# Router matmuls and logits evacuation moved later in the attention group, with the head waits split into a helper

A Trainium2 kernel in raw Bass, reviewed for correctness before it was run.

## The reference

~~~python
import numpy as np
import jax
import jax.numpy as jnp
def _softmax(x, axis=-1):
    return jax.nn.softmax(x, axis=axis)
def _gelu(x):
    return jax.nn.gelu(x, approximate=True)
def _silu(x):
    return jax.nn.silu(x)
def _sigmoid(x):
    return jax.nn.sigmoid(x)
def _layernorm(x, axis=-1, eps=1e-05):
    m = jnp.mean(x, axis=axis, keepdims=True)
    v = jnp.var(x, axis=axis, keepdims=True)
    return (x - m) / jnp.sqrt(v + eps)
def _scatter_add(tgt, idx, src, axis=0):
    return tgt.at[idx].add(src)
def _segment_sum(src, seg, n):
    return jax.ops.segment_sum(src, seg, n)
kernel_name = 'mk_vit_tower_postln_d1_tok_img768_r4_d5e3ba'
def setup_inputs(seed: int=0):
    np.random.seed(seed)
    _w = jnp.asarray
    def _rec_inputs():
        import jax
        import jax.numpy as jnp
        _rk = jax.random.key(seed)
        x = -0.000356955 + 1 * jax.random.normal(jax.random.fold_in(_rk, 1), (64, 3, 96, 96), jnp.float32)
        return x
    x = _rec_inputs()
    def _L0_tok_setup():
        import jax, jax.numpy as jnp
        import numpy as np
        IMAGE_SIZE = 224
        PATCH = 16
        HIDDEN = 192
        C = 3
        key = jax.random.key(seed)
        k1, k2, k3 = jax.random.split(key, 3)
        img = jax.random.normal(k1, (128, C, IMAGE_SIZE, IMAGE_SIZE), dtype=jnp.float32)
        d_in = C * PATCH * PATCH
        bound = 1.0 / np.sqrt(d_in)
        W = jax.random.uniform(k2, (HIDDEN, d_in), jnp.float32, -bound, bound)
        b = jax.random.uniform(k3, (HIDDEN,), jnp.float32, -bound, bound)
        return {'img': img, 'W': W, 'b': b}
    _L0_tok_all = _L0_tok_setup()
    _L0_tok_in = {k: v for k, v in _L0_tok_all.items() if k in ('W', 'b')}
    del _L0_tok_all
    def _L0_attn_setup():
        import jax, jax.numpy as jnp
        import numpy as np
        B, N, C, H = (4, 512, 192, 12)
        D = C // H
        SCALE = D ** (-0.5)
        key = jax.random.key(seed)
        k1, k2, k3 = jax.random.split(key, 3)
        x = jax.random.normal(k1, (B, N, C), dtype=jnp.float32)
        w_qkv = jax.random.normal(k2, (C, 3 * C), dtype=jnp.float32) * 0.02
        w_proj = jax.random.normal(k3, (C, C), dtype=jnp.float32) * 0.02
        b_proj = jnp.zeros((C,), dtype=jnp.float32)
        temperature = jnp.ones((H, 1, 1), dtype=jnp.float32) * 0.5
        return {'x': x, 'w_qkv': w_qkv, 'w_proj': w_proj, 'b_proj': b_proj, 'temperature': temperature}
    _L0_attn_all = _L0_attn_setup()
    _L0_attn_in = {k: v for k, v in _L0_attn_all.items() if k in ('w_qkv', 'w_proj', 'b_proj', 'temperature')}
    del _L0_attn_all
    def _L0_ffn_setup():
        import jax, jax.numpy as jnp
        import numpy as np
        D = 192
        I = 768
        E = 8
        K = 2
        LIMIT = 10.0
        VOCAB = 8192
        def _expert(xf, W1, W2, W3):
            gate = jnp.minimum(xf @ W1, LIMIT)
            up = jnp.clip(xf @ W3, -LIMIT, LIMIT)
            return jax.nn.silu(gate) * up @ W2
        key = jax.random.key(seed)
        ks = jax.random.split(key, 10)
        s = 0.02
        return {'x': jax.random.normal(ks[0], (1, 512, D), dtype=jnp.float32), 'input_ids': jax.random.randint(ks[1], (1, 512), 0, VOCAB, dtype=jnp.int64), 'gate_w': jax.random.normal(ks[2], (D, E), dtype=jnp.float32) * s, 'gate_bias': jnp.zeros((E,), dtype=jnp.float32), 'w1': jax.random.normal(ks[3], (E, D, I), dtype=jnp.float32) * s, 'w2': jax.random.normal(ks[4], (E, I, D), dtype=jnp.float32) * s, 'w3': jax.random.normal(ks[5], (E, D, I), dtype=jnp.float32) * s, 'w1s': jax.random.normal(ks[6], (D, I), dtype=jnp.float32) * s, 'w2s': jax.random.normal(ks[7], (I, D), dtype=jnp.float32) * s, 'w3s': jax.random.normal(ks[8], (D, I), dtype=jnp.float32) * s}
    _L0_ffn_all = _L0_ffn_setup()
    _L0_ffn_in = {k: v for k, v in _L0_ffn_all.items() if k in ('input_ids', 'gate_w', 'gate_bias', 'w1', 'w2', 'w3', 'w1s', 'w2s', 'w3s')}
    del _L0_ffn_all
    return {'x': x, 'L0_tok_W': _L0_tok_in['W'], 'L0_tok_b': _L0_tok_in['b'], 'L0_attn_w_qkv': _L0_attn_in['w_qkv'], 'L0_attn_w_proj': _L0_attn_in['w_proj'], 'L0_attn_b_proj': _L0_attn_in['b_proj'], 'L0_attn_temperature': _L0_attn_in['temperature'], 'L0_ffn_input_ids': _L0_ffn_in['input_ids'], 'L0_ffn_gate_w': _L0_ffn_in['gate_w'], 'L0_ffn_gate_bias': _L0_ffn_in['gate_bias'], 'L0_ffn_w1': _L0_ffn_in['w1'], 'L0_ffn_w2': _L0_ffn_in['w2'], 'L0_ffn_w3': _L0_ffn_in['w3'], 'L0_ffn_w1s': _L0_ffn_in['w1s'], 'L0_ffn_w2s': _L0_ffn_in['w2s'], 'L0_ffn_w3s': _L0_ffn_in['w3s']}
def reference(x, L0_tok_W, L0_tok_b, L0_attn_w_qkv, L0_attn_w_proj, L0_attn_b_proj, L0_attn_temperature, L0_ffn_input_ids, L0_ffn_gate_w, L0_ffn_gate_bias, L0_ffn_w1, L0_ffn_w2, L0_ffn_w3, L0_ffn_w1s, L0_ffn_w2s, L0_ffn_w3s):
    import jax
    import jax.numpy as jnp
    def _L0_tok_ref(img, W, b):
        import jax, jax.numpy as jnp
        import numpy as np
        IMAGE_SIZE = 224
        PATCH = 16
        HIDDEN = 192
        C = 3
        B, Cc, H, Wd = img.shape
        hp, wp = (H // PATCH, W // PATCH if False else Wd // PATCH)
        hp = H // PATCH
        x = img.reshape(B, Cc, hp, PATCH, wp, PATCH)
        x = x.transpose(0, 2, 4, 1, 3, 5)
        x = x.reshape(B, hp * wp, Cc * PATCH * PATCH)
        return jnp.einsum('bld,hd->blh', x, W) + b
    def _L0_attn_ref(x, w_qkv, w_proj, b_proj, temperature):
        import jax, jax.numpy as jnp
        import numpy as np
        B, N, C, H = (4, 512, 192, 12)
        D = C // H
        SCALE = D ** (-0.5)
        b, n, c = x.shape
        h, d = (H, c // H)
        qkv = (x @ w_qkv).reshape(b, n, 3, h, d)
        q, k, v = jnp.moveaxis(qkv, 2, 0)
        q = q.transpose(0, 2, 1, 3)
        k = k.transpose(0, 2, 1, 3)
        v = v.transpose(0, 2, 1, 3)
        attn = jnp.einsum('bhnd,bhmd->bhnm', q, k) * SCALE
        eye = jnp.eye(n, dtype=attn.dtype)
        attn = attn * (1.0 - temperature[None] * eye)
        attn = jax.nn.softmax(attn, axis=-1)
        out = jnp.einsum('bhnm,bhmd->bhnd', attn, v)
        out = out.transpose(0, 2, 1, 3).reshape(b, n, c)
        return out @ w_proj + b_proj
    def _L0_ffn_ref(x, input_ids, gate_w, gate_bias, w1, w2, w3, w1s, w2s, w3s):
        import jax, jax.numpy as jnp
        import numpy as np
        D = 192
        I = 768
        E = 8
        K = 2
        LIMIT = 10.0
        VOCAB = 8192
        def _expert(xf, W1, W2, W3):
            gate = jnp.minimum(xf @ W1, LIMIT)
            up = jnp.clip(xf @ W3, -LIMIT, LIMIT)
            return jax.nn.silu(gate) * up @ W2
        B, T, _ = x.shape
        flat = x.reshape(-1, D)
        N = flat.shape[0]
        scores = jnp.sqrt(jax.nn.softplus(flat @ gate_w))
        routed_scores = scores + gate_bias
        _, indices = jax.lax.top_k(routed_scores, K)
        weights = jnp.take_along_axis(scores, indices, axis=1)
        weights = weights / jnp.clip(weights.sum(axis=-1, keepdims=True), 1e-06)
        combine = jnp.zeros((N, E), dtype=weights.dtype)
        combine = combine.at[jnp.arange(N)[:, None], indices].add(weights)
        y = _expert(flat, w1s, w2s, w3s)
        gate_h = jnp.minimum(jnp.einsum('td,edi->eti', flat, w1), LIMIT)
        up_h = jnp.clip(jnp.einsum('td,edi->eti', flat, w3), -LIMIT, LIMIT)
        h = jax.nn.silu(gate_h) * up_h
        out_e = jnp.einsum('eti,eid->etd', h, w2)
        routed = jnp.einsum('etd,te->td', out_e, combine)
        return (y + routed).reshape(B, T, D)
    h = _L0_tok_ref(x, L0_tok_W, L0_tok_b)
    h = _layernorm(h + _L0_attn_ref(h, L0_attn_w_qkv, L0_attn_w_proj, L0_attn_b_proj, L0_attn_temperature), axis=-1)
    h = _layernorm(h + _L0_ffn_ref(h, L0_ffn_input_ids, L0_ffn_gate_w, L0_ffn_gate_bias, L0_ffn_w1, L0_ffn_w2, L0_ffn_w3, L0_ffn_w1s, L0_ffn_w2s, L0_ffn_w3s), axis=-1)
    return h
_drawn_inputs = setup_inputs
def setup_inputs(seed=0):
    import zlib
    import numpy as np
    out = dict(_drawn_inputs(seed))
    spreads = {'L0_attn_b_proj': (0.0, 0.1),
     'L0_attn_temperature': (0.5, 0.6),
     'L0_ffn_gate_bias': (0.0, 0.51)}
    factors = {'L0_attn_w_qkv': 4.354,
     'L0_attn_w_proj': 4.45,
     'L0_ffn_gate_w': 5.397,
     'L0_ffn_w1': 3.711,
     'L0_ffn_w2': 3.677,
     'L0_ffn_w3': 3.674,
     'L0_ffn_w1s': 3.535,
     'L0_ffn_w2s': 3.529,
     'L0_ffn_w3s': 3.521}
    for name, (base, spread) in spreads.items():
        noise = np.random.default_rng([zlib.crc32(name.encode()), seed]).standard_normal(out[name].shape)
        drawn = base * np.exp(spread * noise) if base else spread * noise
        out[name] = jnp.asarray(drawn.astype(out[name].dtype))
    for name, factor in factors.items():
        out[name] = (out[name] * factor).astype(out[name].dtype)
    return out
~~~

## The kernel before

This version passed the check below.

Parts that the change does not touch are left out, as marked.

~~~python
from contextlib import ExitStack
import numpy as np
import concourse.bass as bass
from concourse import mybir
ALU = mybir.AluOpType
ACT = mybir.ActivationFunctionType
AX = mybir.AxisListType
F32 = mybir.dt.float32
F16 = mybir.dt.float16
I32 = mybir.dt.int32
IMAGES, CHAN, SIDE, PATCH = 64, 3, 96, 16
GRID = SIDE // PATCH
N = GRID * GRID
TOKENS = IMAGES * N
D_IN = CHAN * PATCH * PATCH
C = 192
KI = D_IN // 128
HC = C // 2
HEADS, HD = 12, 16
HH = 3
TRIPLES = HEADS // HH
RT = 64 + HH * HD
ROWS = HH * N
G = 8
GT = G * N
GROUPS = IMAGES // G
TM = 96
GTILES = GT // TM
E, I = 8, 768
IC = I // 128
XT = 128
SHT = TOKENS // XT
RTILES = (2 * TOKENS + E * (XT - 1)) // XT
ALLT = SHT + RTILES
SH1 = 12
SCALE = HD ** -0.5
EPS = 1e-5
LIMIT = 10.0
SILU_LIMIT = LIMIT / (1.0 + float(np.exp(-LIMIT)))
BIG = 1e30
C1 = 128
C2 = C - C1
UPW = 2 * I
DNW = IC * C
STW = 2 * UPW + DNW
TAIL, MAIN, DOWN = 0, UPW, 2 * UPW
MAIN_LO, DOWN_LO = STW, STW + UPW
WF = STW + UPW + DNW
XS = 1024.0
HS = 256.0
WS = 2.0 ** 14
SILU_S, CLIP_HI, CLIP_LO, H_S, Y_S = range(5)
NSC = 5
ROUTE_G = 20
ROUTE_GS = 9
# ... lines 56 to 61 left out
PAR, PAR_W = _columns([
    ("wtok", KI * C), ("wq", 2 * 2 * RT), ("wk", 2 * 2 * RT), ("wv", 2 * C), ("wproj", 2 * C),
    ("btok", 2), ("bproj", 2), ("wgate", 2 * E), ("temp", TRIPLES), ("gbias", E)])
CON, CON_W = _columns([
    ("ident", 128), ("before", XT), ("eye", N), ("qmask", HH), ("omask", HH), ("rank8", E),
    ("steps", SHT), ("tileno", RTILES), ("upto", E * E), ("below", E * E)])
def build_program(nc, xT, params, consts, w_all, out, xbuf, dbuf, ybuf, rbuf):
    ctx = ExitStack()
    def sb(name, shape, dt=F32):
        return ctx.enter_context(nc.sbuf_tensor(name, shape, dt))
    def sem(name):
        return ctx.enter_context(nc.semaphore(name))
    with ctx:
# ... lines 75 to 100 left out
        A_SIZES = [("xin", (128, KI, GT)), ("hT", (HC, 2, G, 64)), ("qblk", (RT, 2, G, ROWS)), ("kT", (RT, 2, GT)),
# ... lines 102 to 107 left out
        B_FROM = sum(int(np.prod(dict(A_SIZES)[n][1:])) for n in ("xin", "hT", "qblk", "kT", "h0b"))
# ... lines 109 to 115 left out
        A = {}
# ... lines 117 to 125 left out
        S, PT = [A["S0"], A["S1"]], [A["PT0"], A["PT1"]]
# ... lines 127 to 142 left out
        FS = STW // (2 * C)
        fin = view(stage[:, 0:FS * 2 * C], (FS, 2, C))
        SE = SHT * E
# ... lines 146 to 151 left out
        bank = [ctx.enter_context(nc.psum_tensor(f"bank{i}", [128, 512], F32)) for i in range(8)]
# ... lines 153 to 197 left out
        s_lg = sem("logits_done")
        s_lgr = sem("logits_ready")
        s_ntemp = sem("temperature_mask")
        s_st = sem("stats_ready")
# ... lines 202 to 265 left out
        ZPART = RTILES // (GROUPS - 2)
        BATCHES = [(0, 6), (6, 12), (12, 18)]
        EMBED_AFTER = (2, 5, 8, 11, 13, 15)
        COUNT_AT = 3
        WEIGHTS_AT = COUNT_AT + 2
        STRAIGHT = SH1
        COMBINE_LAG = 3
        block = ctx.enter_context(nc.Block())
        @block.sync
        def _(sp):
# ... lines 276 to 318 left out
            group(0, choice=False)
            with sp.Fori(1, GROUPS - 2) as g:
                group(g)
            group(GROUPS - 2, load=False)
            def load_x(buf, row, b):
                sp.dma_start(xt[:, b, 0:C], buf[bass.ds(row, XT), :]).then_inc(s_xl[b], 16)
                sp.dma_start(xt[:, b, C:2 * C1], buf[bass.ds(row, XT), C1:C]).then_inc(s_xl[b], 16)
            sp.wait_ge(s_tok, 2 * GROUPS)
            sp.wait_ge(s_h1o, 16 * (GROUPS - 1))
            load_x(xbuf, 0, 0)
            load_x(xbuf, XT, 1)
            group(GROUPS - 1, load=False, store=False, choice=False, tail=False)
            def load_h1(q):
                lo, hi = BATCHES[q]
                sp.dma_start(h1[:, lo:hi, :], xbuf[lo * XT:hi * XT, :].rearrange("(k p) n -> p k n", p=XT)
                             ).then_inc(s_h1in[q], 16)
            sp.wait_ge(s_xd, 1)
            load_x(xbuf, 2 * XT, 0)
            store_group(GROUPS - 1)
            store_choice(GROUPS - 2)
            sp.wait_ge(s_xd, 2)
            load_x(xbuf, 3 * XT, 1)
            sp.wait_ge(s_wlo, 2 * GROUPS)
            load_tail(GROUPS)
            sp.wait_ge(s_h1o, 16 * GROUPS)
            sp.wait_ge(s_lgr, GROUPS)
            sp.wait_ge(s_pj, GROUPS * GTILES)
            load_h1(0)
            sp.wait_ge(s_xd, 3)
            load_x(xbuf, 4 * XT, 0)
            load_h1(1)
            sp.wait_ge(s_xd, 4)
            load_x(xbuf, 5 * XT, 1)
            load_h1(2)
            def next_x(buf, skipped, store):
                def body(n, b):
                    sp.wait_ge(s_xd, n - 1)
                    load_x(buf, (n - skipped) * XT, b)
                    if store:
                        store_y(n - 4, b)
                return body
            def store_y(i, b):
                sp.wait_ge(s_y, i + 1)
                sp.dma_start(ybuf[bass.ds((i - SH1) * XT, XT), :], yy[:, b, :]).then_inc(s_yo[b], 16)
            routed, again = (dbuf, SH1), (xbuf, RTILES)
            tiles_from(sp, 6, SH1, next_x(xbuf, 0, False))
            sp.wait_ge(s_scat, 16 * 2 * SHT)
            tiles_from(sp, SH1, SH1 + 4, next_x(*routed, False))
            tiles_from(sp, SH1 + 4, SH2, next_x(*routed, True))
            tiles_from(sp, SH2, SH2 + 4, next_x(*again, True))
            tiles_from(sp, SH2 + 4, ALLT, next_x(*again, False))
            for q, (lo, hi) in enumerate(BATCHES):
                sp.wait_ge(s_fn, q + 1)
                sp.dma_start(out[lo * XT:hi * XT, :].rearrange("(k p) n -> p k n", p=XT),
                             acc[:, lo:hi, :]).then_inc(s_fo, 16)
            sp.wait_ge(s_fo, 16 * len(BATCHES))
        @block.tensor
        def _(pe):
            def embed(g, mt):
                def wait():
                    if mt == 0:
                        pe.wait_ge(s_xin, g * 16 + 16)
                    if not first(g):
                        pe.wait_ge(s_v, g * 2)
                def chunk(c):
                    if c == 0:
                        wait()
                    m = pe.matmul(bank[mt][0:HC, 0:GT], wtok[:, c, mt * HC:(mt + 1) * HC], xin[:, c, :],
                                  start=(c == 0), stop=(c == KI - 1))
                    if c == KI - 1:
                        m.then_inc(s_tok, 1)
                return chunk
            def project(g, x):
                if x == 0:
                    pe.wait_ge(s_hT, g * 2 + 2)
                elif not first(g):
                    pe.wait_ge(s_sm, g * 2)
                w, b0 = ((wq, 0), (wk, 6))[x]
                for tp in range(2):
                    for c in range(2):
                        m = pe.matmul(bank[b0 + tp][0:RT, 0:GT], w[0:HC, c, tp, :], hT[:, c, :, 0:N],
                                      start=(c == 0), stop=(c == 1))
                    m.then_inc(s_qk, 1)
            def values(g):
                pe.wait_ge(s_q, g * 2 + 2)
                for half in range(2):
                    for pair in range(2):
                        at = half * 4 + pair * 2
                        for c in range(2):
                            st = hT[:, c, at:at + 2, :].rearrange("p r m -> p (r m)")
                            m = pe.matmul(bank[half][:, pair * C:(pair + 1) * C], st, wv[0:HC, c, :],
                                          start=(c == 0), stop=(c == 1))
                    m.then_inc(s_vd, 1)
            def scores(g, h, between=None):
                if h == 0:
                    pe.wait_ge(s_q, g * 2 + 2)
                    pe.wait_ge(s_k, g * 2 + 2)
                n = 0
                for tp in range(2):
                    for b in range(4):
                        for j in range(2):
                            im, at = h * 4 + b, (tp * 4 + b) * N
                            m = pe.matmul(bank[4 + 2 * h + j][0:ROWS, at:at + N],
                                          qblk[64 * j:64 * j + 48, tp, im, :],
                                          kT[64 * j:64 * j + 48, tp, im * N:(im + 1) * N], start=True, stop=True)
                            n += 1
                            if n == 16:
                                m.then_inc(s_S, 1)
                            if h == 0 and n == 14:
                                weights_sum(g, wtotal)
                            if between and n in EMBED_AFTER:
                                between(EMBED_AFTER.index(n))
            def probsT(g, h):
                wait_apart(pe, s_pn, g * 2 + h + 1)
                for pair in range(2):
                    for j in range(2):
                        for tp in range(2):
                            at = ((j * 2 + tp) * 2 + pair) * 2
                            src = S[h][:, at:at + 2, :].rearrange("p r m -> p (r m)")
                            m = pe.transpose(bank[2 + pair][:, (tp * 2 + j) * ROWS:(tp * 2 + j + 1) * ROWS],
                                             src, ident[0:ROWS, 0:ROWS])
                    m.then_inc(s_T, 1)
            def heads(g, h):
                pe.wait_ge(s_v, g * 2 + 2)
                if h == 1:
                    pe.wait_ge(s_oT, g * 4 + 2)
                else:
                    pe.wait_ge(s_sm, g * 2 + 1)
                wait_apart(pe, s_PT, g * 4 + 2 * h + 2)
                for r in range(2):
                    for tp in range(2):
                        for pair in range(2):
                            for j in range(2):
                                t = 2 * tp + j
                                at = (tp * 2 + pair) * ROWS
                                wide = 64 if j == 0 else 48
                                m = pe.matmul(bank[4 + r][64 * j:64 * j + wide, at:at + ROWS],
                                              vv[64 * r:64 * r + N, h * 2 + pair, t * 48:t * 48 + wide],
                                              PT[h][64 * r:64 * r + N, pair, t * ROWS:(t + 1) * ROWS],
                                              start=True, stop=True)
                    m.then_inc(s_O, 1)
            def proj(g):
                pe.wait_ge(s_oT, g * 4 + 4)
                pe.wait_ge(s_h0b, g + 1)
                for t in range(GTILES):
                    o = bank[6 + t // 2][0:TM, (t % 2) * C:(t % 2 + 1) * C]
                    for tp in range(2):
                        pe.matmul(o, oT[:, tp, t * TM:(t + 1) * TM], wproj[0:RT, tp, :],
                                  start=(tp == 0), stop=False, skip_group_check=True)
                    for c in range(2):
                        m = pe.matmul(o[:, c * HC:(c + 1) * HC], h0b[:, c, t * TM:(t + 1) * TM],
                                      ident[0:HC, 0:HC], start=False, stop=(c == 1), skip_group_check=True)
                    m.then_inc(s_pj, 1)
            def router_T(g, b0=2):
                pe.wait_ge(s_h1, g * GTILES + GTILES)
                for t in range(GTILES):
                    for c in range(2):
                        at = ((t % 2) * 2 + c) * TM
                        m = pe.transpose(bank[b0 + t // 2][0:HC, at:at + TM],
                                         h1g[:, t, c * HC:(c + 1) * HC], ident[0:TM, 0:TM])
                    if t > 0:
                        m.then_inc(s_hTd, 1)
            def router(g, b0=2):
                pe.wait_ge(s_h1T, g * 2 + 2)
                for t in range(GTILES):
                    for c in range(2):
                        m = pe.matmul(bank[b0 + 1][0:TM, 400 + t * E:400 + (t + 1) * E], h1T[:, t, c, :],
                                      wgate[0:HC, c, :], start=(c == 0), stop=(c == 1))
                m.then_inc(s_lg, 1)
            def weights_sum(e, o):
                pe.wait_ge(s_wm, e * 2 + 2)
                for part in range(2):
                    m = pe.matmul(o, ones[:, :], wsq[:, part:part + 1], start=(part == 0), stop=(part == 1),
                                  skip_group_check=True)
                m.then_inc(s_wM, 1)
            def counts(i):
                pe.wait_ge(s_both, 1)
                pe.wait_ge(s_xT, i + 2)
                o = bank[7][:, 2 * XT:2 * XT + SE + E]
                pe.matmul(o[:, 0:SE], before16[:, :], both[:, :], start=True, stop=False, skip_group_check=True)
                pe.matmul(o[:, SE:], ones16[:, :], both[:, SE - E:], start=False, stop=False, skip_group_check=True)
                for d in range(1, SHT + 1):
                    n = (SHT - d) * E if d > 1 else SE - E
                    if d > 1:
                        n += E
                    m = pe.matmul(o[:, d * E:d * E + n], ones16[:, :], both[:, 0:n], start=False, stop=(d == SHT),
                                  skip_group_check=True)
                m.then_inc(s_cnt, 1)
            def X(i, b):
                pe.wait_ge(s_xl[b], (i - b) * 16 + 32)
                if not first(i):
                    pe.wait_ge(s_xT, i)
                if isinstance(i, int) and i == COUNT_AT + 2:
                    pe.wait_ge(s_cntr, 1)
                for c in range(2):
                    m = pe.transpose(bank[7][:, c * XT:(c + 1) * XT], xt[:, b, c * C1:(c + 1) * C1], ident)
                m.then_inc(s_xd, 1)
            def U(i, b, off):
                pe.wait_ge(s_xT, i + 1)
                for n in range(2):
                    for k in range(2):
                        if not first(i):
                            pe.wait_ge(s_sg if k == 0 else s_up, i * 2 + n - 1)
                        col = k * I + n * (I // 2)
                        parts = ((0, 0, MAIN), (0, 0, MAIN_LO), (1, 0, MAIN), (0, 1, TAIL), (1, 1, TAIL))
                        for z, (lo, tail, at) in enumerate(parts):
                            m = pe.matmul(bank[2 * k + n][:, 0:I // 2], xT16[:, b, lo, tail, :],
                                          W16[:, bass.ds(off + at + col, I // 2)],
                                          start=(z == 0), stop=(z == len(parts) - 1))
                        m.then_inc(s_ud, 1)
            def H(i):
                for q in range(2):
                    pe.wait_ge(s_h, i * 2 + q + 1)
                    for c in range(3):
                        ic = q * 3 + c
                        m = pe.transpose(bank[4 + q][:, c * XT:(c + 1) * XT], hh[:, ic * 128:(ic + 1) * 128], ident)
                    m.then_inc(s_hd, 1)
            def D(i, off, summing=False):
                pe.wait_ge(s_hlo, i * 2 + 2)
                if not first(i):
                    pe.wait_ge(s_y, i)
                if summing:
                    weights_sum(E, wtotal_last)
                for ic in range(IC):
                    for z, (lo, at) in enumerate(((0, DOWN), (0, DOWN_LO), (1, DOWN))):
                        m = pe.matmul(bank[6][:, 0:C], hhT[:, lo, ic, :], W16[:, bass.ds(off + at + ic * C, C)],
                                      start=(ic == 0 and z == 0), stop=(ic == IC - 1 and z == 2))
                m.then_inc(s_yd, 1)
            def shared(i):
                return 0
            def expert_of(i):
                return pe.value_load(tile_w[0:1, bass.ds(i - SH1, 1)], min_val=0, max_val=E * WF)
            def step(i, b, prev, cur, more=True, counting=False, summing=False):
                prev, cur = prev(i - 1), cur(i)
                H(i - 1)
                if more:
                    X(i + 1, 1 - b)
                U(i, b, cur)
                if counting:
                    counts(i)
                D(i - 1, prev, summing)
            pe.wait_ge(s_par, 32)
            pe.wait_ge(s_zero, 1)
            for mt in range(2):
                put = embed(0, mt)
                for c in range(KI):
                    put(c)
            project(0, 0)
            project(0, 1)
            values(0)
            def group(g, start=False, last=False):
                scores(g, 0, None if last else embed(g + 1, 0))
                if not start:
                    router_T(g - 1)
                scores(g, 1, None if last else embed(g + 1, 1))
                if not start:
                    router(g - 1)
                    pe.wait_ge(s_lgr, g)
                probsT(g, 0)
                if not last:
                    project(g + 1, 0)
                heads(g, 0)
                probsT(g, 1)
                if not last:
                    project(g + 1, 1)
                heads(g, 1)
                if not last:
                    values(g + 1)
                    pe.wait_ge(s_k, g * 2 + 4)
                else:
                    X(0, 0)
                    pe.wait_ge(s_xT, 1)
                proj(g)
            group(0, start=True)
            with pe.Fori(1, GROUPS - 1) as g:
                group(g)
            group(GROUPS - 1, last=True)
            U(0, 0, 0)
            router_T(GROUPS - 1, 4)
            X(1, 1)
            router(GROUPS - 1, 4)
            pe.wait_ge(s_lgr, GROUPS)
            for i in range(1, COUNT_AT + 2):
                step(i, i % 2, shared, shared, counting=(i == COUNT_AT), summing=(i == COUNT_AT + 1))
            tiles_from(pe, COUNT_AT + 2, SH1, lambda i, b: step(i, b, shared, shared))
            pe.wait_ge(s_pos, 2)
            pe.wait_ge(s_wlo, 2 * (E + 1))
            step(SH1, 0, shared, expert_of)
            tiles_from(pe, SH1 + 1, SH2, lambda i, b: step(i, b, expert_of, expert_of))
            step(SH2, SH2 % 2, expert_of, shared)
            tiles_from(pe, SH2 + 1, ALLT - 1, lambda i, b: step(i, b, shared, shared))
            step(ALLT - 1, (ALLT - 1) % 2, shared, shared, more=False)
            H(ALLT - 1)
            D(ALLT - 1, 0)
        @block.scalar
        def _(act):
            AC = nc.scalar
            def hT_out(g):
                if not first(g):
                    act.wait_ge(s_h0b, g)
                for mt in range(2):
                    act.wait_ge(s_tok, g * 2 + mt + 1)
                    AC.activation(hT[:, mt, :, 0:N], bank[mt][0:HC, 0:GT].rearrange("p (b n) -> p b n", b=G),
                                  ACT.Identity, bias=P("btok")[0:HC, mt:mt + 1]).then_inc(s_hT, 1)
            def k_out(g):
                for tp in range(2):
                    act.wait_ge(s_qk, g * 4 + 3 + tp)
                    AC.copy(kT[:, tp, :], bank[6 + tp][0:RT, 0:GT]).then_inc(s_k, 1)
            def v_out(g):
                for half in range(2):
                    act.wait_ge(s_vd, g * 2 + half + 1)
                    AC.copy(vv[:, half * 2:half * 2 + 2, :],
                            bank[half][:, 0:2 * C].rearrange("p (a n) -> p a n", a=2)).then_inc(s_v, 1)
            def exps(g, h):
                act.wait_ge(s_sub, g * 2 + h + 1)
                AC.activation(S[h][:, :, 0:N], S[h][:, :, 0:N], ACT.Exp).then_inc(s_ex, 1)
            def probsT_out(g, h):
                for pair in range(2):
                    act.wait_ge(s_T, g * 4 + h * 2 + pair + 1)
                    AC.copy(PT[h][:, pair, :], bank[2 + pair][:, 0:TRIPLES * ROWS]).then_inc(s_PT, 1)
            def h1T_out(g, b0=2):
                act.wait_ge(s_hTd, g * 2 + 1)
                AC.copy(h1T[:, 0:2, :, :], bank[b0][0:HC, 0:4 * TM]
                        .rearrange("p (t c n) -> p t c n", t=2, c=2)).then_inc(s_h1T, 1)
                act.wait_ge(s_hTd, g * 2 + 2)
                AC.copy(h1T[:, 2, :, :], bank[b0 + 1][0:HC, 0:2 * TM]
                        .rearrange("p (c n) -> p c n", c=2)).then_inc(s_h1T, 1)
            def logits_out(g, b0=2):
                act.wait_ge(s_lg, g + 1)
                if not first(g):
                    act.wait_ge(s_rc, g)
                src = bank[b0 + 1][0:TM, 400:400 + GTILES * E]
                AC.activation(rl[:, 1, :], src, ACT.Abs).then_inc(s_ra, 1)
                AC.copy(rl[:, 0, :], src).then_inc(s_lgr, 1)
                act.wait_ge(s_ra, g * 3 + 1)
                AC.activation(rl[:, 2, :], rl[:, 1, :], ACT.Exp, scale=-1.0).then_inc(s_ra, 1)
            def softplus_ln(g):
                act.wait_ge(s_ra, g * 3 + 2)
                AC.activation(rl[:, 3, :], rl[:, 2, :], ACT.Ln, bias=ones[0:TM, 0:1]).then_inc(s_ra, 1)
            def weights_hi(e, parts=(0, 1)):
                wait_apart(act, s_ws, e + 1)
                for part in parts:
                    a, b = ((MAIN, STW), (TAIL, MAIN))[part]
                    AC.activation(W16[:, bass.ds(e * WF + a, b - a)], stage[:, a:b], ACT.Copy,
                                  scale=wscale[:, 0:1]).then_inc(s_whi, 1)
            def weights_squares(e):
                for i, (a, b) in enumerate(((MAIN, STW), (TAIL, MAIN))):
                    wait_apart(act, s_win[i], e * 16 + 16)
                    AC.activation(W16[:, bass.ds(e * WF + a, b - a)], stage[:, a:b], ACT.Square,
                                  accum_out=wsq[:, i:i + 1]).then_inc(s_wm, 1)
            def group(g, start=False, last=False):
                exps(g, 0)
                if not start:
                    h1T_out(g - 1)
                weights_hi(g, (0,))
                if not last:
                    hT_out(g + 1)
                if not start:
                    logits_out(g - 1)
                exps(g, 1)
                probsT_out(g, 0)
                if not start:
                    softplus_ln(g - 1)
                weights_hi(g, (1,))
                probsT_out(g, 1)
                if not last:
                    k_out(g + 1)
                    v_out(g + 1)
                    weights_squares(g + 1)
            def scale(i, c):
                if isinstance(i, int) and (i < SH1 or i >= SH2):
                    return shc[:, c:c + 1]
                return sct[:, c, bass.ds(i - SH1, 1)]
            def x_hi(i, b):
                act.wait_ge(s_xd, i + 1)
                AC.activation(xT16[:, b, 0, :, :], bank[7][:, 0:2 * XT].rearrange("p (c n) -> p c n", c=2),
                              ACT.Copy, scale=XS).then_inc(s_xh, 1)
            def silu(i, col):
                for n in range(2):
                    if not first(i):
                        act.wait_ge(s_h, i * 2 + n - 1)
                    wait_apart(act, s_ud, i * 4 + 2 * n + 1)
                    AC.activation(sg[:, n * (I // 2):(n + 1) * (I // 2)], bank[n][:, 0:I // 2], ACT.Silu,
                                  scale=col).then_inc(s_sg, 1)
            def h_hi(i, col):
                for q in range(2):
                    wait_apart(act, s_hd, i * 2 + q + 1)
                    AC.activation(hhT[:, 0, q * 3:q * 3 + 3, :], bank[4 + q][:, 0:3 * XT]
                                  .rearrange("p (c n) -> p c n", c=3), ACT.Copy, scale=col).then_inc(s_hhi, 1)
            def y_out(i, b, reused=True):
                if reused:
                    act.wait_ge(s_yo[b], (i - (SH1 + b)) * 8)
                wait_apart(act, s_yd, i + 1)
                AC.activation(yy[:, b, :], bank[6][:, 0:C], ACT.Copy, scale=scale(i, Y_S)).then_inc(s_y, 1)
            def step(i, b, prev, cur, more=True):
                h_hi(i - 1, scale(i - 1, H_S) if prev else shc[:, H_S:H_S + 1])
                if more:
                    x_hi(i + 1, 1 - b)
                silu(i, scale(i, SILU_S) if cur else shc[:, SILU_S:SILU_S + 1])
            act.wait_ge(s_par, 32)
            act.wait_ge(s_zero, 1)
            hT_out(0)
            k_out(0)
            v_out(0)
            weights_squares(0)
            group(0, start=True)
            group(1)
            with act.Fori(2, GROUPS - 1) as g:
                group(g)
            group(GROUPS - 1, last=True)
            x_hi(0, 0)
            act.wait_ge(s_shc, 1)
            silu(0, shc[:, SILU_S:SILU_S + 1])
            h1T_out(GROUPS - 1, 4)
            x_hi(1, 1)
            logits_out(GROUPS - 1, 4)
            h_hi(0, shc[:, H_S:H_S + 1])
            softplus_ln(GROUPS - 1)
            x_hi(2, 0)
            silu(1, shc[:, SILU_S:SILU_S + 1])
            for i in range(2, WEIGHTS_AT):
                if i == COUNT_AT:
                    weights_squares(E)
                step(i, i % 2, False, False)
            weights_hi(E)
            tiles_from(act, WEIGHTS_AT, SH1, lambda i, b: step(i, b, False, False))
            act.wait_ge(s_pos, 2)
            step(SH1, 0, False, True)
            for i in (SH1 + 1, SH1 + 2):
                step(i, i % 2, True, True)
                y_out(i - 1, (i - 1) % 2, reused=False)
            def routed(i, b):
                step(i, b, True, True)
                y_out(i - 1, 1 - b)
            tiles_from(act, SH1 + 3, SH2, routed)
            step(SH2, SH2 % 2, True, False)
            y_out(SH2 - 1, (SH2 - 1) % 2)
            tiles_from(act, SH2 + 1, ALLT - 1, lambda i, b: step(i, b, False, False))
            step(ALLT - 1, (ALLT - 1) % 2, False, False, more=False)
            h_hi(ALLT - 1, shc[:, H_S:H_S + 1])
        @block.vector
        def _(dve):
            V = nc.vector
            def q_out(g):
                for tp in range(2):
                    dve.wait_ge(s_qk, g * 4 + 1 + tp)
                    src = bank[tp][0:RT, 0:GT].rearrange("p (b o n) -> p b o n", b=G, o=1).to_broadcast([RT, G, HH, N])
                    msk = K("qmask")[0:RT].rearrange("p (o h u) -> p o h u", o=1, u=1).to_broadcast([RT, G, HH, N])
                    V.tensor_tensor(qblk[:, tp].rearrange("p b (h n) -> p b h n", h=HH), src, msk,
                                    ALU.mult).then_inc(s_q, 1)
            def mask_max(g, h):
                dve.wait_ge(s_S, g * 2 + h + 1)
                s = S[h][:, :, 0:N]
                for j in range(2):
                    m = V.tensor_tensor(S[h][:, j * 8:j * 8 + 8, 0:N].rearrange("p (t b) m -> p t b m", t=2),
                                        bank[4 + 2 * h + j][0:ROWS, 0:8 * N].rearrange("p (t b m) -> p t b m", t=2, b=4),
                                        tmask[:, j].rearrange("p t (o m) -> p t o m", o=1)
                                        .to_broadcast([ROWS, 2, 4, N]), ALU.mult)
                m.then_inc(s_sm, 1)
                dve.wait_ge(s_sm, g * 2 + h + 1)
                V.tensor_reduce(smax[:, h, :], s, AX.X, ALU.max).then_inc(s_mx, 1)
                dve.wait_ge(s_mx, g * 2 + h + 1)
                V.tensor_tensor(s, s, smax[:, h, :].rearrange("p (s o) -> p s o", o=1).to_broadcast([ROWS, 16, N]),
                                ALU.subtract).then_inc(s_sub, 1)
            def sums(g, h):
                dve.wait_ge(s_ex, g * 2 + h + 1)
                V.tensor_reduce(ssum[:, h, :], S[h][:, :, 0:N], AX.X, ALU.add).then_inc(s_su, 1)
                dve.wait_ge(s_su, g * 2 + h + 1)
                V.reciprocal(ssum[:, h, :], ssum[:, h, :]).then_inc(s_sr, 1)
            def heads_out(g, h, between=lambda: None):
                for r in range(2):
                    dve.wait_ge(s_O, g * 4 + h * 2 + r + 1)
                for k in range(HH):
                    for r in range(2):
                        src = bank[4 + r][0:RT, 0:4 * ROWS].rearrange("p (t a x) -> p t a x", t=2, a=2)[:, :, :, k * N:(k + 1) * N]
                        at = (h * 4 + r * 2) * N
                        dst = oT[:, :, at:at + 2 * N].rearrange("p t (a n) -> p t a n", a=2)
                        msk = K("omask")[0:RT, k:k + 1]
                        if k == 0:
                            V.tensor_scalar(dst, src, msk, None, ALU.mult).then_inc(s_ext, 1)
                        else:
                            dve.wait_ge(s_ext, g * 8 + h * 4 + (k - 1) * 2 + r + 1)
                            V.scalar_tensor_tensor(out=dst, in0=src, scalar=msk, in1=dst, op0=ALU.mult,
                                                   op1=ALU.add).then_inc(s_ext if k < HH - 1 else s_oT, 1)
                        between()
            def norm(g, between):
# ... lines 805 to 815 left out
                dve.wait_ge(s_rstd, g + 1)
                if not first(g):
                    dve.wait_ge(s_h1o, g * 16)
                    dve.wait_ge(s_hTd, g * 2)
# ... lines 820 to 822 left out
            def choice(g):
# ... lines 824 to 832 left out
                over_e = lambda v: v.rearrange("p (t o) -> p t o", o=1).to_broadcast([TM, GTILES, E])
                dve.wait_ge(s_lgr, g + 1)
                dve.wait_ge(s_ra, g * 3 + 3)
                step(V.tensor_scalar(d, e, 1.0, -1.0, ALU.add, ALU.add))
# ... lines 837 to 917 left out
            def group(g, start=False, last=False):
# ... lines 919 to 930 left out
                between()
                if not last:
                    q_out(g + 1)
                between(2)
# ... lines 935 to 954 left out
            def up_h(i, hi, lo):
                for n in range(2):
# ... lines 957 to 960 left out
                    dve.wait_ge(s_sg, i * 2 + n + 1)
                    if not first(i):
                        dve.wait_ge(s_hd, i * 2)
                    V.scalar_tensor_tensor(out=hh[:, part], in0=sg[:, part], scalar=SILU_LIMIT, in1=up[:, part],
# ... lines 965 to 1066 left out
            CLIPS = shc[:, CLIP_HI:CLIP_HI + 1], shc[:, CLIP_LO:CLIP_LO + 1]
# ... lines 1068 to 1157 left out
        def _(pool):
            PO = nc.gpsimd
# ... lines 1160 to 1165 left out
            def h0b_out(g):
                before = None if first(g) else pool.compute_val(g * GTILES)
                wait_apart(pool, s_hT, g * 2 + 2)
                if before is not None:
                    pool.wait_ge(s_pj, before)
                for mt in range(2):
# ... lines 1172 to 1182 left out
            def scores_sqrt(g):
                pool.wait_ge(s_rg, g * ROUTE_G + ROUTE_GS)
                if not first(g):
                    wait_apart(pool, s_rco, g * 16)
                PO.tensor_tensor(rout[:, :, 2, :], rl[:, 6, :].rearrange("p (t e) -> p t e", t=GTILES),
                                 phalf[:, :].rearrange("p (t e) -> p t e", t=GTILES), ALU.pow).then_inc(s_rs, 1)
            def group(g, start=False, last=False):
                normalise(g, 0)
                normalise(g, 1)
                if not start:
                    scores_sqrt(g - 1)
                pool.wait_ge(s_var, g + 1)
                PO.tensor_tensor(rstd, veps, mhalf[0:TM, 0:GTILES], ALU.pow).then_inc(s_rstd, 1)
                if not last:
                    h0b_out(g + 1)
            h0b_out(0)
# ... lines 1199 to 1252 left out
def kernel(x, L0_tok_W, L0_tok_b, L0_attn_w_qkv, L0_attn_w_proj, L0_attn_b_proj, L0_attn_temperature,
# ... lines 1254 to 1277 left out
    consts = _pack(CON, CON_W, 128, {
        "ident": np.eye(128, dtype=np.float32),
        "before": np.triu(np.ones((XT, XT), np.float32), 1),
        "eye": np.tile(np.eye(N, dtype=np.float32), (HH, 1)),
# ... lines 1282 to 1300 left out
    aps = {n: nc.dram_tensor(n, a.shape, F32, kind="ExternalInput").ap() for n, a in arrays.items()}
    out = nc.dram_tensor("out", (TOKENS, C), F32, kind="ExternalOutput").ap()
    rows = RTILES * XT
    xbuf = nc.dram_tensor("xbuf", (TOKENS, C), F32, kind="Internal").ap()
    dbuf = nc.dram_tensor("dbuf", (rows, C), F32, kind="Internal").ap()
    ybuf = nc.dram_tensor("ybuf", (rows, C), F32, kind="Internal").ap()
    rbuf = nc.dram_tensor("rbuf", (TOKENS, 3 * E), F32, kind="Internal").ap()
# ... lines 1308 to 1311 left out
~~~

## The change

The change takes the previous group's router off the critical path of the attention group. TensorE goes from the second half of the scores straight to transposing the first half's probabilities. It runs the router once those transposes have been copied out of bank 3, and it waits for the logits only before the second half's transposes. ScalarE moves `logits_out` behind `probsT_out(g, 0)` to match, so that `exps(g, 1)` no longer queues behind the router.

~~~diff
--- before.py
+++ after.py
@@ -437,15 +437,16 @@
                             src = S[h][:, at:at + 2, :].rearrange("p r m -> p (r m)")
                             m = pe.transpose(bank[2 + pair][:, (tp * 2 + j) * ROWS:(tp * 2 + j + 1) * ROWS],
                                              src, ident[0:ROWS, 0:ROWS])
                     m.then_inc(s_T, 1)
-            def heads(g, h):
+            def heads_wait(g, h):
                 pe.wait_ge(s_v, g * 2 + 2)
                 if h == 1:
                     pe.wait_ge(s_oT, g * 4 + 2)
                 else:
                     pe.wait_ge(s_sm, g * 2 + 1)
                 wait_apart(pe, s_PT, g * 4 + 2 * h + 2)
+            def heads(g, h):
                 for r in range(2):
                     for tp in range(2):
                         for pair in range(2):
                             for j in range(2):
@@ -570,18 +571,21 @@
                 scores(g, 0, None if last else embed(g + 1, 0))
                 if not start:
                     router_T(g - 1)
                 scores(g, 1, None if last else embed(g + 1, 1))
-                if not start:
-                    router(g - 1)
-                    pe.wait_ge(s_lgr, g)
                 probsT(g, 0)
                 if not last:
                     project(g + 1, 0)
+                heads_wait(g, 0)
+                if not start:
+                    router(g - 1)
                 heads(g, 0)
+                if not start:
+                    pe.wait_ge(s_lgr, g)
                 probsT(g, 1)
                 if not last:
                     project(g + 1, 1)
+                heads_wait(g, 1)
                 heads(g, 1)
                 if not last:
                     values(g + 1)
                     pe.wait_ge(s_k, g * 2 + 4)
@@ -672,13 +676,12 @@
                     h1T_out(g - 1)
                 weights_hi(g, (0,))
                 if not last:
                     hT_out(g + 1)
-                if not start:
-                    logits_out(g - 1)
                 exps(g, 1)
                 probsT_out(g, 0)
                 if not start:
+                    logits_out(g - 1)
                     softplus_ln(g - 1)
                 weights_hi(g, (1,))
                 probsT_out(g, 1)
                 if not last:
~~~

## The check

The check is the build for the chip, then a run in the instruction-level simulator with its race detector on. The run must end, and the outputs must be finite and agree with the reference within bounds. The ways it can end:

A. it passes
B. a data race: two accesses to the same memory (SBUF, PSUM or DRAM) that nothing orders, a PSUM bank conflict among them
C. a semaphore race: a wait that different increments can meet, or an increment or clear that is not ordered with a wait and can change what the wait sees
D. deadlock or hang: instructions wait on each other for ever, whether the build finds the cycle, the simulator stops, or the run times out
E. NaN or inf turns up in an output or on the way
F. wrong values: finite, but they differ from the reference by more than the check allows
G. a read of memory that was never written or still holds another tile's data, or an access out of bounds
H. the build refuses the kernel: no space, an operand or instruction that the hardware rules do not allow, or a check of the builder such as low-precision accumulation
I. the chip stops the program with an error

## The review, before the run

**Banks 2 and 3, TensorE against ScalarE (highest risk).** Among the users of these banks in group g:
- `router_T(g-1)` writes bank 2 columns 0:384 and bank 3 columns 0:192.
- `h1T_out(g-1)` on ScalarE reads those columns.
- `router(g-1)` writes bank 3 columns 400:424.
- `probsT(g, h)` writes columns 0:432 of both banks, since ROWS = 108.

Router after `probsT(g, 0)` is safe. `heads_wait(g, 0)` waits for `s_PT` at 4g+2, so both copies of half 0 are finished before columns 400:424 are overwritten.

Logits before `probsT(g, 1)` are safe. `pe.wait_ge(s_lgr, g)` covers the Abs and the copy, which run in order on ScalarE.

`probsT(g, 0)` after `h1T_out(g-1)` is the doubtful pair. Before the change, `router(g-1)` stood in front of `probsT(g, 0)` and opened with `pe.wait_ge(s_h1T, g * 2 + 2)`, which is 2g for group g-1. The `s_lgr` wait also lay between them. Both now come after `probsT(g, 0)`.

These are the TensorE waits left between `router_T(g-1)` and that write:
- `embed(g+1, 1)` waits for `s_v` at 2(g+1). `v_out(g)` gave that in ScalarE's group g-1, so it is too early.
- `scores(g, 1)` has no wait of its own.
- `probsT(g, 0)` waits for `s_pn` at 2g+1.

The `s_pn` chain runs back through Pool `normalise(g, 0)` to VectorE `sums(g, 0)`, which waits for `s_ex` at 2g+1. That count comes from `exps(g, 0)`. ScalarE issues `exps(g, 0)` before `h1T_out(g-1)`, so the chain does not cover the h1T copies.

Take g = 1. ScalarE finishes `exps(1, 0)` and starts copying banks 2 and 3 to `h1T`. Nothing visible stops TensorE from transposing into the same columns. The copies need roughly 0.9 µs, while sum, reciprocal and normalise probably need more than 2 µs. Values would then probably come out right, but only by timing. The Trainium skill's PSUM page says two engines on one bank and quadrant are not arbitrated and must be guarded by semaphore.

One thing could close the gap. If VectorE waited for `s_whi` of this group before `sums(g, 0)`, `weights_hi(g, (0,))` would order the copies transitively. Those lines are left out. Placing a long low-part pass ahead of the critical sums looks unlikely, because `s_ex` at 2g+1 arrives well before that `s_whi`.

**Deadlock.** `choice(g-1)` waits for `s_lgr` and for `s_ra` at 3g. In the old order `softplus_ln(g-1)` already followed `probsT_out(g, 0)`, so VectorE must already start the choice after `mask_max(g, 1)` and `sums(g, 0)`. The new chain adds `project(g+1, 0)`, `heads_wait(g, 0)` and the router. These need `s_hT` at 2g+4, `s_v` at 2g+2, `s_sm` at 2g+1, `s_PT` at 4g+2 and `s_h1T` at 2g, and none depends on later VectorE work. No cycle was found.

**Counts.** No increment was added or removed. `s_lg`, `s_lgr`, `s_ra` and `s_h1T` each keep ScalarE or TensorE as sole producer. Groups 0, 1, the loop and the last group keep matching `start` guards. The tail still uses `router(GROUPS - 1, 4)` with its own wait.

**`h1T` in SBUF.** `h1T_out(g)` waits for `s_hTd` from `router_T(g)`, which TensorE issues after `router(g-1)`. Safe.

**`rl`.** The `s_rc` wait in `logits_out` is unchanged. Safe.

**Banks 4 and 5.** `heads(g, 0)` still follows `s_sm`, and `heads(g, 1)` still follows `s_oT` at 4g+2. Safe.

**Accumulation bits.** Each router pair starts and stops before the next one starts, and transposes accumulate nothing. Safe.

**Build, shapes, numerics.** Instructions and operands are unchanged. Only their order differs.

The place that deserves the least trust is `probsT(g, 0)` following `scores(g, 1)` with no `s_h1T` wait.

A 0.17, B 0.74, C 0.02, D 0.04, E 0.003, F 0.015, G 0.005, H 0.005, I 0.002

Forecast: B

## The result

The version failed with a data race.

~~~text
PsumBankConflict: PSUM bank conflict (core 0): PE WRITE(bank2) and the earlier Activation READ(bank2) both use PSUM bank 2, partitions 0-31, and nothing orders them: the earlier instruction is Activation instruction #26 and engine PE is only synchronized with Activation instructions through #25. Two engines may not access one 2048-byte PSUM bank within the same 32-partition quadrant at the same time, reads included and whether or not their bytes overlap (here partitions 0-95 on Activation and 0-127 on PE): the bank is one single-ported RAM per partition and the hardware does not arbitrate. On trn2 the NEFF runs to completion and NRT reports TRAINIUM_NC_ERROR_TYPE_PSUM_COLLISION (NRT_EXEC_COMPLETED_WITH_ERR, code 1004), a colliding read can return corrupted data and a colliding Activation or DVE write is mostly dropped; measured for every pairing of a PE write, an Activation read or write and a DVE read or write in one block, clean across quadrants and across banks. Order the two with a semaphore wait, or put them on different banks. (neuron-cc's scheduler fences such pairs, in a pass concourse does not run; Tile serializes the accesses to each PSUM bank.)
Prior Instruction I-2903 : ACT TensorCopy wait:S[h1T_done]>=1 out=[dt.float32@arena_set+10896:[[12544, 96], [1, 384]]] in=[dt.float32@bank2_set:[[512, 96], [1, 384]]]  update:S[h1T_ready]++1
Current Instruction I-645 :  PE Matmult wait:S[probs_ready]>=R[PE_tmp_641] out=[dt.float32@bank2_set:[[512, 128], [1, 108]]] in=[dt.float32@con_set:[[495, 108], [1, 108]], dt.float32@arena_set+6400:[[12544, 108], [1, 128]]] start_tensor_calc=True stop_tensor_calc=True is_transpose=True tile_size=(128, 128) tile_position=(0, 0) 
~~~

## The repair

A later version passed the same check. Against the failing version:

~~~diff
--- before.py
+++ after.py
@@ -566,18 +566,20 @@
                     put(c)
             project(0, 0)
             project(0, 1)
             values(0)
             def group(g, start=False, last=False):
                 scores(g, 0, None if last else embed(g + 1, 0))
                 if not start:
                     router_T(g - 1)
                 scores(g, 1, None if last else embed(g + 1, 1))
+                if not start:
+                    pe.wait_ge(s_h1T, g * 2)
                 probsT(g, 0)
                 if not last:
                     project(g + 1, 0)
                 heads_wait(g, 0)
                 if not start:
                     router(g - 1)
                 heads(g, 0)
                 if not start:
                     pe.wait_ge(s_lgr, g)
~~~

## Why

**The fault.** `router(g - 1)` was more than its three matmul pairs. Its first line, `pe.wait_ge(s_h1T, g * 2 + 2)` called with g - 1, told TensorE that both `h1T_out(g - 1)` copies had finished reading banks 2 and 3. Behind it, `pe.wait_ge(s_lgr, g)` implied the same, because ScalarE runs `logits_out` after `h1T_out`. Both stood in front of `probsT(g, 0)`. The change moved both behind it, and nothing replaced them.

**The instructions.** The prior one waits for `h1T_done` at 1 and reads 96 partitions by 384 columns of bank 2. That is the first copy of `h1T_out(0)`, `bank[b0][0:HC, 0:4 * TM]`, which ScalarE runs in its unrolled `group(1)`. The current one is a transpose of width 108 = ROWS at column 0 of bank 2. It waits for `probs_ready` against a register, so it lies in TensorE's `Fori`. It fits the first transpose of `probsT(g, 0)`, and with copy 0 as its partner the trip is g = 1.

**The arithmetic.** Count ScalarE's compute instructions:
- 1–8: `hT_out(0)`, `k_out(0)`, `v_out(0)`, `weights_squares(0)`, two each.
- 9–24, group 0: `exps(0, 0)` 9, `weights_hi` 10, `hT_out(1)` 11–12, `exps(0, 1)` 13, `probsT_out(0, 0)` 14–15, `weights_hi` 16, `probsT_out(0, 1)` 17–18, `k_out(1)` 19–20, `v_out(1)` 21–22, `weights_squares(1)` 23–24.
- 25: `exps(1, 0)`.
- 26: the first copy of `h1T_out(0)`.

The message says TensorE is synchronized "only" through #25 and names #26 as the reader. That fits the chain behind the `s_pn` wait: `normalise(1, 0)` follows `sums(1, 0)`, which waits for `s_ex` at 3, and `exps(1, 0)` gives that count. The body of `normalise` is left out, but the number 25 fits this reading. It also rules out a hidden edge through `weights_hi(1, (0,))`, which would be #28.

The second copy, #27, reads bank 3 columns 0:192, and `probsT` with pair 1 writes bank 3. That pair is equally unordered by the printed lines. The message shown names one conflict, and not this one.

**The repair.** The added line `pe.wait_ge(s_h1T, g * 2)` under `if not start:` restores the edge. `h1T_out` increments `s_h1T` twice per group, so 2g is reached only when both copies for groups 0 to g - 1 are complete. At g = 1 the value is 2, which covers #26 and #27 and so both banks. This cures the fault, because the reads must end before the transposes start.

It closes no cycle. `h1T_out(g - 1)` waits for `s_hTd` from `router_T(g - 1)`, which stands earlier in TensorE's code, and for nothing from `probsT(g, 0)`. The wait inside `router` has the same value and is now already met there. Only the `s_h1T` wait returns to the front; the router and the `s_lgr` wait stay late, so the aim of the change survives.

**What has nothing to do with it.** The `heads_wait` split keeps the order of bank 3's logits columns after the half-0 copies, through `s_PT`. Moving `logits_out` on ScalarE goes with the later router: left in place, it would stand before `probsT_out(g, 0)` and wait for a router that TensorE runs only after that copy. The moved `s_lgr` wait still protects `probsT(g, 1)`.

**Not settled.** The message reports missing order. It does not say whether the two accesses overlapped in time, or whether the output would have been wrong.

## On a chip

It can do harm. The Trainium skill's PSUM page says that a TensorE write and a ScalarE read of one bank and quadrant at the same time raise `PSUM_COLLISION`, mostly with wrong data for the reader; and since columns 0:108 lie inside the copied 0:384, a transpose that lands first would also put probabilities into `h1T`. Whether the two meet in time on a chip is not shown, since the slower softmax chain may usually keep them apart.

## The review in hindsight

The review was right in cause and letter. The deciding step was listing every TensorE wait left between `router_T(g-1)` and `probsT(g, 0)` and following each back to a ScalarE instruction. It found that the `s_pn` chain ends at `exps(g, 0)`, which ScalarE issues before `h1T_out(g-1)`. The message's #25 and #26 are these two instructions. Its one escape, an edge through `weights_hi`, was rightly rated unlikely.

One weak step is the timing: "The copies need roughly 0.9 µs, while sum, reciprocal and normalise probably need more than 2 µs." It starts both clocks at the end of `exps(1, 0)`. Both figures are estimates, and even a sure margin would not be an order. The forecast did not rest on it.

## What to carry to other kernels

When a block of instructions moves later on one engine, list the waits it carried and ask which later instructions leaned on them. A wait at the head of a helper may be the only order for a bank that the helper itself does not overwrite. For each PSUM bank, follow the next writer's remaining waits back to a numbered instruction of the reading engine and check that it is not earlier than the read. A slower chain elsewhere is not an order.
